# A change to a kernel

A Trainium2 kernel in raw Bass. Each change is traced through the code before it is run; then its result is given, and at the end why.

## The inputs

From the reference program:

~~~python
kernel_name = 'mk_gps_d2_gnn_r8_f0ffe3'
~~~

The reference program's inputs, by name, type and shape:

~~~text
x: float32 [3125, 512]
src: int32 [53125]
dst: int32 [53125]
edge_attr_32: float32 [53125, 32]
edge_attr_4: float32 [53125, 4]
L0_gnn_Wk: float32 [512, 512]
L0_gnn_bk: float32 [512]
L0_gnn_Wq: float32 [512, 512]
L0_gnn_bq: float32 [512]
L0_gnn_Wv: float32 [512, 512]
L0_gnn_bv: float32 [512]
L0_gnn_Wff: float32 [512, 512]
L0_gnn_bff: float32 [512]
L0_mix_qkv_w: float32 [1536, 512]
L0_mix_qkv_b: float32 [1536]
L0_mix_out_w: float32 [512, 512]
L0_mix_out_b: float32 [512]
L0_mix_ln_gamma: float32 [512]
L0_mix_ln_beta: float32 [512]
L0_ffn_Wg: float32 [512, 8]
L0_ffn_bg: float32 [8]
L0_ffn_W1: float32 [8, 512, 256]
L0_ffn_b1: float32 [8, 256]
L0_ffn_W2: float32 [8, 256, 512]
L0_ffn_b2: float32 [8, 512]
L1_gnn_W_pre0: float32 [128, 128]
L1_gnn_b_pre0: float32 [128]
L1_gnn_W_pre1: float32 [128, 128]
L1_gnn_W_nd0: float32 [128, 128]
L1_gnn_b_nd0: float32 [128]
L1_gnn_W_nd1: float32 [128, 128]
L1_gnn_W_g1: float32 [256, 256]
L1_gnn_b_g1: float32 [256]
L1_gnn_W_g2: float32 [256, 256]
L1_gnn_b_g2: float32 [256]
L1_gnn_W_f1: float32 [32, 32]
L1_gnn_W_f2: float32 [32, 512]
L1_gnn_W_s1: float32 [384, 32]
L1_gnn_W_s2: float32 [32, 512]
L1_gnn_W_o0: float32 [128, 128]
L1_gnn_b_o0: float32 [128]
L1_gnn_W_o1: float32 [128, 128]
L1_mix_W_qkv: float32 [1536, 512]
L1_mix_W_proj: float32 [512, 512]
L1_mix_b_proj: float32 [512]
L1_ffn_Wg: float32 [512, 16]
L1_ffn_bg: float32 [16]
L1_ffn_We: float32 [16, 512, 512]
L1_ffn_be: float32 [16, 512]
~~~

## The kernel

This version passes the check below. Parts that the changes do not touch are left out, as marked.

~~~python
from contextlib import ExitStack
import concourse.bass as bass
from concourse import mybir
F32 = mybir.dt.float32
I32 = mybir.dt.int32
I16 = mybir.dt.int16
BF16 = mybir.dt.bfloat16
F16 = mybir.dt.float16
ALU = mybir.AluOpType
ACT = mybir.ActivationFunctionType
AX = mybir.AxisListType.X
RMAX = bass.bass_isa.ReduceOp.max
P = 128
N = 3125
D = 512
NT = -(-N // P)
NP = NT * P
E = 53125
EU = 16
ET = -(-E // (P * EU)) * EU
EB = ET // EU
EH = EU // 2
U = 5
NB = NT // U
H = 8
DH = D // H
KC = D // P
ACCW = D + H
HW = D // 2 + H // 2
# ... lines 30 to 37 left out
HID = 32
STATS = 7
ST = (ET * P + NT * (P - 1)) // P
# ... lines 41 to 55 left out
DW = 3 * P + HID
SW = 3 * P + D
def need(eng, sem, value):
    if isinstance(value, int) and value <= 0:
        return
    eng.wait_ge(sem, value)
# ... lines 62 to 74 left out
class Stage:
    def __init__(self, nc, name):
        self.nc, self.name, self.ctx, self.sems = nc, name, ExitStack(), []
    def __enter__(self):
        self.ctx.__enter__()
        return self
    def __exit__(self, *a):
        if self.sems:
            self.nc.clear_and_free_semaphores(self.sems)
            self.nc.all_engine_barrier()
        return self.ctx.__exit__(*a)
    def sb(self, name, shape, dt=F32):
        return self.ctx.enter_context(self.nc.sbuf_tensor(f"{self.name}_{name}", shape, dt))
    def ps(self, name, shape, dt=F32):
        return self.ctx.enter_context(self.nc.psum_tensor(f"{self.name}_{name}", shape, dt))
    def sem(self, name):
        self.sems.append(self.nc.alloc_semaphore(name=f"{self.name}_{name}"))
        return self.sems[-1]
class Steps:
    def __init__(self, eng, sem, per_pass):
        self.eng, self.sem, self.per_pass, self.base, self.k = eng, sem, per_pass, 0, 0
# ... lines 96 to 104 left out
def norm_factors(vec, s_step, at, keep, tmp, eps=1e-5):
# ... lines 106 to 126 left out
def clear_sums(eng, s_z, zero, acc, width, k):
    rows = acc[1].rearrange("(p r) w -> p (r w)", p=P)
# ... lines 129 to 132 left out
def sort_keys(vec, s_k, s_key, s_cnt, s_member, sort, keep):
# ... lines 134 to 180 left out
    def rows(c):
# ... lines 182 to 204 left out
def front0(nc, io, keep):
    with Stage(nc, "f0") as s:
        sort = keep.sort
        s.sb("tables_tail", [P, 3 * ACCW + 10 * D - NT * D // 2])
        W = s.sb("w", [P, KC, 3 * D])
        bq, bkv = s.sb("bq", [P, KC]), s.sb("bkv", [P, 2, D])
        gamma, beta = s.sb("gamma", [P, KC]), s.sb("beta", [P, KC])
        half, upper = s.sb("half", [P, 2]), s.sb("upper", [P, P])
        ones, zeros = s.sb("ones", [P, P]), s.sb("zeros", [P, D])
        bias, xn, xnT, xhT, rows = keep.tables.bias, keep.tables.xn, keep.tables.xnT, keep.tables.xhT, keep.tables.rows
# ... lines 215 to 218 left out
        sort.groups, sort.zero = s.sb("groups", [P, NT]), s.sb("zero", [P, 1])
# ... lines 220 to 225 left out
        s_w, s_wm = [s.sem(f"weights{k}") for k in range(3)], [s.sem(f"mixer_weights{k}") for k in range(3)]
# ... lines 227 to 251 left out
        with nc.Block() as block:
# ... lines 253 to 500 left out
            def _(act):
# ... lines 502 to 549 left out
                def part(n, k):
# ... lines 551 to 575 left out
            def _(pe):
# ... lines 577 to 646 left out
                def sums(b, last):
# ... lines 648 to 681 left out
def attend0(nc, io, keep):
    with Stage(nc, "s0") as s:
        R, NL, T, VH = 12, 2, 3, H // 2
        MESSAGE, SUM, ADD, LEAD = 7, 8, 9, 4
        G = ST // 4
# ... lines 687 to 690 left out
        kv = s.sb("kv", [P, R, D + ACCW])
        line, ones1 = free[0:1, 5 * D:6 * D].bitcast(BF16).rearrange("p (k n) -> p k n", k=NL), s.sb("ones1", [1, P], BF16)
# ... lines 693 to 709 left out
        def half(t, k):
            return kv[:, t % R, D + HW * k:D + HW * (k + 1)]
        def weights(t, k):
            return half(t, k)[:, D // 2:HW]
        with nc.Block() as block:
            @block.sync
            def _(sp):
# ... lines 717 to 719 left out
                def line_in(q):
                    need(sp, s_bc, q - NL + 1)
                    sp.dma_start(line[:, q % NL, :], lines[q:q + 1, :]).then_inc(s_line[q % NL], 16)
# ... lines 723 to 725 left out
            def _(pool):
# ... lines 727 to 732 left out
                def message(t):
                    pool.wait_ge(s_exp, t // 4 + 1)
                    pool.wait_ge(s_g[t % R], 16 * (t // R + 1))
                    rows = half(t, 0)[:, 0:D // 2].rearrange("p (h d) -> p h d", h=VH)
                    pool.tensor_tensor(rows, rows, weights(t, 0).unsqueeze(2).broadcast_to([P, VH, DH]), ALU.mult).then_inc(s_first, 1)
# ... lines 738 to 745 left out
            def _(vec):
# ... lines 747 to 752 left out
                def product(t):
                    vec.wait_ge(s_g[t % R], 16 * (t // R + 1))
                    vec.wait_ge(s_mm, t + 1)
                    vec.tensor_tensor(kv[:, t % R, 0:D], pq[t % 2][:], kv[:, t % R, 0:D], ALU.mult).then_inc(s_prod, 1)
                def score(t):
                    vec.wait_ge(s_prod, t + 1)
                    need(vec, s_exp, t // 4 - 3)
                    vec.tensor_reduce(scores(t), by_head(kv[:, t % R, 0:D]), AX, ALU.add).then_inc(s_att, 1)
# ... lines 761 to 807 left out
            def _(act):
# ... lines 809 to 843 left out
                def message(t):
                    act.wait_ge(s_exp, t // 4 + 1)
                    act.wait_ge(s_g[t % R], 16 * (t // R + 1))
                    for h in range(VH):
                        rows = half(t, 1)[:, DH * h:DH * (h + 1)]
# ... lines 849 to 868 left out
            def _(pe):
                pe.wait_ge(s_const, 2)
                def spread(q):
                    pe.wait_ge(s_line[q % NL], 16 * (q // NL + 1))
                    need(pe, s_awayT, q)
                    pe.matmul(pd[:], ones1[:], line[:, q % NL, :], start=True, stop=True).then_inc(s_bc, 1)
# ... lines 875 to 887 left out
                def sums(t):
# ... lines 889 to 932 left out
def merge0(nc, io, keep):
    with Stage(nc, "g0") as s:
        W, w_out = s.sb("w", [P, KC, D]), s.sb("w_out", [P, KC, D])
# ... lines 936 to 940 left out
        s_w, s_extra, s_bias, s_res = s.sem("weights"), s.sem("output_biases"), s.sem("bias_sum"), s.sem("with_biases")
# ... lines 942 to 946 left out
        with nc.Block() as block:
# ... lines 948 to 960 left out
            def _(pool):
                pool.dma_start(extra[:, 0, :], io["b_res"][:, :]).then_inc(s_extra, 16)
                pool.dma_start(extra[:, 1, :], io["b_res2"][:, :]).then_inc(s_extra, 16)
                pool.wait_ge(s_extra, 32)
# ... lines 965 to 970 left out
            def _(vec):
                st = Steps(vec, s_st, 2)
                def norm_edges(i, j):
                    n = U * i + j
                    st.begin(n)
                    sums = keep.acc[:, n, :].rearrange("p (k c) -> p k c", k=2)
# ... lines 977 to 1011 left out
            def _(act):
                act.dma_start(w_out[:], io["w_out0"].rearrange("(c p) n -> p c n", p=P)).then_inc(s_w, 16)
                act.dma_start(W[:], io["w_ff"].rearrange("(c p) n -> p c n", p=P)).then_inc(s_w, 16)
# ... lines 1015 to 1039 left out
            def _(pe):
                def sums(i, j):
# ... lines 1042 to 1044 left out
                    head_sums(pe, q[:, j, :], keep.ksum, pn[n % 2]).then_inc(s_pn, 1)
# ... lines 1046 to 1053 left out
                turn_kv(pe, keep.kv, keep.ident, pk[1]).then_inc(s_kv, 1)
# ... lines 1055 to 1094 left out
def gates0(nc, io, keep):
    with Stage(nc, "r0") as s:
# ... lines 1097 to 1105 left out
        place, pick, part = s.sb("place", [P, NT, NX0]), s.sb("pick", [P, 2, NT, NX0]), s.sb("part", [P, 2, NT, NX0])
# ... lines 1107 to 1109 left out
        padded, rows = s.sb("padded", [P, NX0], I32), s.sb("rows", [P, 2, NT], I32)
        pos, row, tile = (s.sb(n, [P, 2, NT]) for n in ("pos", "row", "tile"))
        reached, owner = s.sb("reached", [1, XO, NX0]), s.sb("owner", [1, XO])
        with ExitStack() as early:
            xT = early.enter_context(nc.sbuf_tensor("r0_xT", [P, 2, KC, U * P], F32))
# ... lines 1115 to 1120 left out
        s_w, s_up, s_xn, s_tp, s_xT, s_l, s_lT, s_g, s_e, s_v = (s.sem(n) for n in (
            "weights", "constants", "normed", "transposed", "xT", "logits", "logitsT", "turned", "exps", "steps"))
# ... lines 1123 to 1306 left out
def experts0(nc, io, keep):
    with Stage(nc, "e0") as s:
        FC = QF // P
        RX, RY = 6, 4
        xrow, xT = s.sb("xrow", [P, RX, D]), s.sb("xT", [P, 2, D])
        pre, hid, hT = (s.sb(n, [P, 2, QF]) for n in ("pre", "hid", "hT"))
        y = s.sb("y", [P, RY, D])
        tp, py = ([s.ps(f"{n}{k}", [P, D]) for k in range(2)] for n in ("tp", "py"))
# ... lines 1315 to 1317 left out
        line, junk = s.sb("line", [P, 2, EH, P], I16), s.sb("junk", [P, 2, P])
        go, leads = s.sb("go", [P, 2, ET]), s.sb("leads", [P, ET], I32)
        s_low, s_cnt, s_lead, s_lead_out = (s.sem(n) for n in ("lower", "counts", "lead_steps", "leads_out"))
        s_line = [s.sem(f"line{k}") for k in range(2)]
        s_zero, s_z = s.sem("zero"), s.sem("sums_cleared")
        s_x, s_out = ([s.sem(f"{n}{k}") for k in range(r)] for n, r in (("gathered", RX), ("row_out", RY)))
        s_tp, s_xT, s_h, s_pre, s_hid, s_tg, s_hT, s_mm, s_y = (s.sem(n) for n in (
            "transposed", "xT", "hidden", "biased", "gelus", "gelusT", "hT", "products", "rows"))
        with nc.Block() as block:
            @block.sync
            def _(sp):
# ... lines 1329 to 1331 left out
                for n in range(XS):
# ... lines 1333 to 1336 left out
                    if n == 2 * EB + 1:
                        sp.wait_ge(s_lead, LEAD_STEPS)
                        sp.dma_start(io["lead_ix1"][:, :], leads[:]).then_inc(s_lead_out, 16)
# ... lines 1340 to 1344 left out
            def _(pool):
                pool.memset(zero[:], 0.0).then_inc(s_zero, 1)
                sources = io["src_lines"]
                def lines(b):
                    need(pool, s_cnt, EH * (b - 1))
                    mine = sources[EH * P * b:EH * P * (b + 1)].partition_broadcast(P)
                    pool.dma_start(line[:, b % 2].rearrange("p t n -> p (t n)"), mine).then_inc(s_line[b % 2], 16)
# ... lines 1352 to 1362 left out
            def _(vec):
                expert = []
                def first(n):
# ... lines 1366 to 1369 left out
                    vec.tensor_tensor(pre[:, n % 2, :], ph[n % 2][:, 0:QF], keep.b1[:, expert[n], :], ALU.add).then_inc(s_pre, 1)
# ... lines 1371 to 1382 left out
                for n in range(XS + 2):
# ... lines 1384 to 1391 left out
                    if n == 2 * EB:
                        vec.wait_ge(s_cnt, ET)
                        lead_rows(vec, s_lead, keep.src, count, spare, go, leads)
            @block.scalar
            def _(act):
                def turned(n):
                    act.wait_ge(s_tp, n + 1)
                    need(act, s_h, n - 1)
                    act.activation(xT[:, n % 2, :], tp[n % 2][:], ACT.Copy).then_inc(s_xT, 1)
                def gelu(n):
                    act.wait_ge(s_pre, n + 1)
# ... lines 1403 to 1417 left out
            def _(pe):
# ... lines 1419 to 1450 left out
                for n in range(XS + 2):
                    if n + 1 < XS:
                        turn(n + 1)
                    if n < XS:
                        hidden(n)
                    if 1 <= n <= XS:
# ... lines 1457 to 1462 stand in the diff
        w_pre0, w_pre1, w_nd0, w_nd1 = (s.sb(n, [P, P]) for n in ("w_pre0", "w_pre1", "w_nd0", "w_nd1"))
        w_g1, w_g2 = s.sb("w_g1", [P, 2, 2 * P]), s.sb("w_g2", [P, 2, 2 * P])
        b_g, b_pre0, b_nd0 = s.sb("b_g", [P, 2, 2]), s.sb("b_pre0", [P, 1]), s.sb("b_nd0", [P, P])
        w_s = s.sb("w_s", [P, 2, HID])
        xn = s.sb("xn", [P, U, D])
        xT = s.sb("xT", [P, 2, KC, GN])
        sq, gated = s.sb("sq", [P, 3, GN]), s.sb("gated", [P, 3, GN])
        n1, p0 = s.sb("n1", [P, GN]), s.sb("p0", [P, GN])
        g1, g2 = s.sb("g1", [P, 2, GN]), s.sb("g2", [P, 2, GN])
        srow, drow = s.sb("srow", [P, U, D]), s.sb("drow", [P, U, DW])
        tp = [s.ps(f"tp{k}", [P, D]) for k in range(2)]
        pr = [s.ps(f"pr{k}", [P, D]) for k in range(2)]
        pg = [s.ps(f"pg{k}", [P, D]) for k in range(4)]
        s_w, s_wab = s.sem("weights"), s.sem("folded")
        s_xn, s_res, s_tp, s_xT, s_p0, s_p0T, s_pr, s_drow = (s.sem(n) for n in (
            "normed", "residual", "transposed", "xT", "scalars", "scalarsT", "projections", "destination_rows"))
        s_sq, s_sum, s_n1, s_g1, s_g1T, s_g2, s_g2T, s_x1, s_nd, s_row = (s.sem(n) for n in (
            "squares", "square_sums", "norms", "hidden", "hiddenT", "gates", "gatesT", "gated", "node_rows", "rows"))
        s_xout, s_rout = s.sem("xT_out"), s.sem("rows_out")
        RG = 2 * U
        back, tmp = s.sb("back", [P, RG, D]), s.sb("tmp", [P, 2, U])
        resid = s.sb("resid", [P, 2, NT])
        s_back = [s.sem(f"row_back{k}") for k in range(RG)]
# ... lines 1486 to 1493 stand in the diff
                sp.dma_start(w_s[:, 0], io["w_s1"][0:P, :]).then_inc(s_w, 16)
                sp.dma_start(w_s[:, 1], io["w_s1"][P:2 * P, :]).then_inc(s_w, 16)
# ... lines 1496 to 1498 left out
                by_s = io["srow"].rearrange("(t p) w -> p t w", p=P)
                by_d = io["drow"].rearrange("(t p) w -> p t w", p=P)
                sums = io["acc1"][0][0:NP, :].rearrange("(t p) w -> p t w", p=P)
                def body(i):
                    for j in range(U):
                        sp.wait_ge(s_xT, U * i + j + 1)
                        sp.dma_start(io["xhT"][U * i + j].rearrange("p (c n) -> p c n", c=KC), xT[:, i % 2, :, P * j:P * (j + 1)]).then_inc(s_xout, 16)
                    sp.wait_ge(s_drow, U * (i + 1))
                    sp.dma_start(by_d[:, U * i:U * (i + 1), :], drow[:]).then_inc(s_rout, 16)
# ... lines 1508 to 1516 stand in the diff
            def _(pool):
                def gathers(i):
# ... lines 1519 to 1529 left out
            def _(vec):
# ... lines 1531 to 1534 left out
                    vec.scalar_tensor_tensor(keep.X[:, n, :], back[:, 2 * (n % U) + k, :], keep.gates[:, k, n:n + 1], keep.X[:, n, :],
                                             ALU.mult, ALU.add).then_inc(s_a1 if k else s_a0, 1)
                def factors(i):
# ... lines 1538 to 1545 stand in the diff
                        if 1 <= j <= U:
                            add(n - 1, 1)
                        if j >= 2:
                            vec.wait_ge(s_a1, n - 1)
                            vec.bn_stats(keep.stats[:, n - 2, :], keep.X[:, n - 2, :]).then_inc(s_stats, 1)
                    vec.wait_ge(s_stats, U * (i + 1))
                    norm_factors(vec, s_v, NORM * i, factors(i), tmp)
                def inverse_roots(i):
                    nodes = slice(U * i, U * (i + 1))
# ... lines 1555 to 1566 left out
                def square_sums(i):
                    vec.wait_ge(s_sq, i + 1)
                    vec.tensor_tensor(sq[:, 0, :], sq[:, 0, :], sq[:, 1, :], ALU.add).then_inc(s_sum, 1)
                    vec.wait_ge(s_sum, 2 * i + 1)
                    vec.tensor_tensor(sq[:, 0, :], sq[:, 0, :], sq[:, 2, :], ALU.add).then_inc(s_sum, 1)
                def node_row(i, j):
# ... lines 1573 to 1588 stand in the diff
                        vec.wait_ge(s_v, NORM * (i + 2))
                        normed(i + 1)
                    if i + 2 < NB:
                        back_rows(i + 2)
                    vec.wait_ge(s_g2T, 4 * (i + 1))
                    need(vec, s_nd, U * i)
                    vec.tensor_tensor(gated[:], xT[:, i % 2, 1:4, :], g2[:, 1, :].unsqueeze(1).broadcast_to([P, 3, GN]),
# ... lines 1596 to 1605 left out
            def _(act):
# ... lines 1607 to 1613 left out
                def turned(i):
# ... lines 1615 to 1622 left out
                    act.activation(sq[:], xT[:, i % 2, 1:4, :], ACT.Square).then_inc(s_sq, 1)
# ... lines 1624 to 1640 left out
                def body(i):
# ... lines 1642 to 1652 left out
                    for j in range(U):
                        act.wait_ge(s_pr, U * i + j + 1)
                        act.activation(drow[:, j, :], pr[j % 2][:, 0:DW], ACT.Copy).then_inc(s_drow, 1)
# ... lines 1656 to 1670 left out
            def _(pe):
# ... lines 1672 to 1680 left out
                def scalars(i):
                    pe.wait_ge(s_xT, U * (i + 1))
                    need(pe, s_row, U * i)
                    for h in range(2):
                        pe.matmul(pr[h][:, 0:HW], w_pre0[:], xT[:, i % 2, 0, HW * h:HW * (h + 1)], start=True, stop=True).then_inc(s_p0, 1)
                def hidden(i):
                    need(pe, s_g2T, 4 * i)
                    for k in range(4):
                        f, h = k // 2, k % 2
                        half = slice(HW * h, HW * (h + 1))
                        pe.matmul(pg[k][:, 0:HW], w_g1[:, 0, P * f:P * (f + 1)], xT[:, i % 2, 0, half], start=True, stop=False)
                        if k == 0:
# ... lines 1693 to 1698 stand in the diff
                        if j >= 2:
                            pe.wait_ge(s_drow, n - 1)
                        cols = slice(P * j, P * (j + 1))
                        for c in range(3):
                            pe.matmul(pr[j % 2][:, P * c:P * (c + 1)], xT[:, i % 2, 1 + c, cols], w_pre1[:], start=True, stop=True)
                        pe.matmul(pr[j % 2][:, 3 * P:DW], p0[:, cols], w_s[:, 0, :], start=True, stop=True).then_inc(s_pr, 1)
                def gates(i):
                    pe.wait_ge(s_g1T, 4 * (i + 1))
                    for k in range(4):
                        f, h = k // 2, k % 2
                        half = slice(HW * h, HW * (h + 1))
                        pe.matmul(pg[k][:, 0:HW], w_g2[:, 0, P * f:P * (f + 1)], g1[:, 0, half], start=True, stop=False)
                        pe.matmul(pg[k][:, 0:HW], w_g2[:, 1, P * f:P * (f + 1)], g1[:, 1, half], start=False, stop=True).then_inc(s_g2, 1)
                def sources(i):
                    pe.wait_ge(s_x1, i + 1)
                    pe.wait_ge(s_drow, U * (i + 1))
                    for j in range(U):
# ... lines 1716 to 1718 left out
                        cols = slice(P * j, P * (j + 1))
                        pe.matmul(pr[j % 2][:, 0:P], g2[:, 0, cols], w_nd0[:], start=True, stop=True)
                        for c in range(3):
                            ins = pe.matmul(pr[j % 2][:, P * (c + 1):P * (c + 2)], gated[:, c, cols], w_nd1[:], start=True, stop=True)
# ... lines 1723 to 1729 stand in the diff
                    destinations(i)
                    gates(i)
                    if i + 1 < NB:
                        turns(i + 1)
                    sources(i)
def edges1(nc, io, keep):
    with Stage(nc, "m1") as s:
        S, R, B = 12, 4, 4
# ... lines 1738 to 1746 stand in the diff
        val, kvs = s.sb("val", [P, KC, P + 1]), keep.kv
        ksum, z = s.sb("ksum", [P, KC, H]), key[0:H, 0:P]
# ... lines 1749 to 1757 stand in the diff
        w = s.sb("w", [P, 2, D])
        xs, xd = s.sb("xs", [P, 2, D]), s.sb("xd", [P, 2, 3 * P])
        dot = s.sb("dot", [P, 2, P])
# ... lines 1761 to 1768 stand in the diff
        s_add = [s.sem(f"added{k}") for k in range(R)]
# ... lines 1770 to 1776 stand in the diff
        s_two, s_pq, s_pn, s_po, s_turn, s_kw = (s.sem(n) for n in (
            "ones", "query_products", "head_sums", "output_products", "kv_turned", "folded"))
        s_px, s_q, s_key, s_val, s_kvs, s_kv = (s.sem(n) for n in (
            "mixer_products", "queries", "keys", "values", "kv_sums", "kv"))
# ... lines 1781 to 1792 left out
        with nc.Block() as block:
            @block.sync
            def _(sp):
                def line_in(g):
                    need(sp, s_same, g - G + 1)
                    mine = io["src_lines"][BW * g:BW * (g + 1)].partition_broadcast(P)
                    sp.dma_start(line[:, g % G].rearrange("p t n -> p (t n)"), mine).then_inc(s_line[g % G], 16)
                def attributes(b):
                    need(sp, s_h, EU // B * (b - 1))
                    sp.dma_start(attr[:, b % 2, :], io["attr"][b]).then_inc(s_attr[b % 2], 16)
                def node_in(m, h):
                    if m < NT:
                        need(sp, s_px, PX * (m - 2) + 2)
                    else:
                        sp.wait_ge(s_px, PX * (min(m - 2, NT - 1)) + 2)
# ... lines 1808 to 1832 stand in the diff
            def _(pool):
                def gather(b, k):
                    t = EU * b + k
                    need(pool, s_msg, t - S + 1)
                    need(pool, s_h, 4 * b + k // 4 - 1)
                    for n, row, table in ((0, drow[:, k % SD, :], io["drow"]), (1, srow[:, (EU * b + k) % S, :], io["srow"])):
                        pool.indirect_dma_start(
                            row, None, table,
                            bass.IndirectOffsetOnAxis(ap=ig[:, n, t:t + 1], axis=0),
                        ).then_inc(s_g[t % S], 16)
                def scatter(b, k):
# ... lines 1844 to 1847 left out
                    pool.indirect_dma_start(
                        io["acc1"][k % NACC], bass.IndirectOffsetOnAxis(ap=il[:, t:t + 1], axis=0),
                        out[:, k % R, :], None, compute_op=ALU.add,
                    ).then_inc(s_add[k % R], 16)
                def body(b):
                    for k in range(EU):
                        if there := at(b, k + GATHER):
# ... lines 1855 to 1864 stand in the diff
                scatter(EB - 1, EU - 2)
                scatter(EB - 1, EU - 1)
                for r in range(R):
                    pool.wait_ge(s_add[r], 16 * (ET // R))
            @block.vector
            def _(vec):
                vec.memset(val[:, :, P:P + 1], 1.0).then_inc(s_val, 1)
# ... lines 1872 to 1878 stand in the diff
                vec.wait_ge(s_pre, 2)
                st = Steps(vec, s_st, DV)
                def pair(b, k):
                    vec.wait_ge(s_g[(EU * b + k) % S], 32 * ((EU * b + k) // S + 1))
                    vectors = drow[:, k % SD, 0:3 * P]
                    vec.tensor_tensor(vectors, vectors, srow[:, (EU * b + k) % S, 0:3 * P], ALU.mult).then_inc(s_prod, 1)
# ... lines 1885 to 1949 left out
                def by_heads():
                    vec.wait_ge(s_half, 16)
                    vec.wait_ge(s_two, 2)
                    vec.wait_ge(s_kvs, 2 * NT + 1)
# ... lines 1954 to 1964 left out
                def kv_sums(n, part):
                    chunks, width = (slice(0, 3), 3) if part == 0 else (slice(3, KC), 1)
                    vec.wait_ge(s_px, PX * n + 3 + part)
                    vec.wait_ge(s_kvs, 2 * n + part + 1)
                    vec.tensor_tensor(kvs[:, chunks, :], kvs[:, chunks, :],
                                      px[:, 0:width * (P + 1)].rearrange("p (c n) -> p c n", c=width), ALU.add).then_inc(s_kvs, 1)
                for k in range(B):
                    pair(0, k)
                for k in range(B, PAIR):
                    pair(0, k)
                hidden(0, 0)
                def body(b):
                    for k in range(EU):
# ... lines 1978 to 1983 left out
                for b in range(EB):
                    body(b)
                residual(NT - 1)
# ... lines 1987 to 2003 stand in the diff
                    need(act, s_msg, t - 1)
                    act.activation(xs[:, par, :], srow[:, (EU * b + k) % S, 3 * P:SW], ACT.Copy, scale=sh[:, t, 0:1])
                    for c in range(3):
                        ins = act.activation(xd[:, par, P * c:P * (c + 1)], srow[:, (EU * b + k) % S, P * (4 + c):P * (5 + c)], ACT.Copy,
                                             scale=sh[:, t, 1 + c:2 + c])
# ... lines 2009 to 2029 left out
                def away_from(q, a):
                    if a == 0:
                        act.wait_ge(s_line[q % G], 16 * (q // G + 1))
# ... lines 2033 to 2040 left out
                def rows(b, k):
# ... lines 2042 to 2045 left out
                def mixer(b, k):
                    h, j = slot(b, k)
                    n = kv_node(h)
                    if n is not None and j == 6:
                        act.wait_ge(s_px, PX * n + 2)
                        act.wait_ge(s_val, n + 1)
                        act.activation(val[:, :, 0:P], px[:].rearrange("p (c n) -> p c n", c=KC), ACT.Copy).then_inc(s_val, 1)
# ... lines 2053 to 2093 left out
            def _(pe):
                pe.wait_ge(s_pre, 2)
                def inner(b, k):
# ... lines 2097 to 2100 left out
                    for c in range(3):
                        ins = pe.matmul(pip[:, P * (k % B):P * (k % B + 1)], drow[:, k % SD, P * c:P * (c + 1)], keep.ident[:],
                                        start=c == 0, stop=c == 2)
                    ins.then_inc(s_ip, 1)
                def mixer(b, k):
                    h, j = slot(b, k)
                    n = kv_node(h)
# ... lines 2108 to 2114 stand in the diff
                    if n is not None and j in (4, 5):
                        if j == 4:
                            pe.wait_ge(s_key, n + 1)
                        rows(n, (2 * (j - 4), 2 * (j - 4) + 1), 2 * D)
                    if n is not None and j == 7:
                        pe.wait_ge(s_val, n + 2)
                        for c in range(3):
                            ins = pe.matmul(px[:, (P + 1) * c:(P + 1) * (c + 1)], key[:, P * c:P * (c + 1)], val[:, c, :],
# ... lines 2123 to 2125 left out
                    if n is not None and j == 0:
                        pe.wait_ge(s_kvs, 2 * n + 2)
                        pe.matmul(px[:, 0:P + 1], key[:, 3 * P:D], val[:, 3, :], start=True, stop=True).then_inc(s_px, 1)
                    if h == FOLD and j == 2:
                        pe.wait_ge(s_kv, 2)
                        turn_kv(pe, kvs, keep.ident, px).then_inc(s_turn, 1)
                    if h == FOLD and j >= 4:
                        c = j - 4
                        if c == 0:
                            pe.wait_ge(s_wp, 16)
# ... lines 2136 to 2141 left out
                def rows(n, chunks, first):
# ... lines 2143 to 2147 left out
                def query(n, j):
# ... lines 2149 to 2166 left out
                    elif j == 5:
                        pe.wait_ge(s_rq, n + 1)
                        if n == 0:
                            pe.wait_ge(s_heads, 16)
# ... lines 2171 to 2173 left out
                    elif j in (6, 7):
                        if j == 6:
                            if n == 0:
                                pe.wait_ge(s_extra, 16)
                                pe.wait_ge(s_two, 2)
# ... lines 2179 to 2184 left out
                def hidden(b, k):
# ... lines 2186 to 2188 left out
                    for n in range(B):
                        rows = slice(HID * n, HID * (n + 1))
# ... lines 2191 to 2197 left out
                def weights(b, k):
# ... lines 2199 to 2203 left out
                    pe.matmul(pwf[k % 2][:], hid[turned, par, P:2 * P], w_f2[turned, :], start=True, stop=True).then_inc(s_wm, 1)
                def sums(b, k):
# ... lines 2206 to 2230 left out
def merge1(nc, io, keep):
    with Stage(nc, "g1") as s:
# ... lines 2233 to 2235 left out
        s_w = s.sem("weights")
# ... lines 2237 to 2239 left out
        with nc.Block() as block:
            @block.sync
            def _(sp):
                def body(i):
                    for j in range(U):
                        n = U * i + j
                        need(sp, s_ta, n - U + 1)
                        rows = bass.ds(n * P, P)
                        sp.dma_start(a0[:, j, :], io["acc1"][0][rows, :]).then_inc(s_in[j], 16)
                        sp.dma_start(a1[:, j, :], io["acc1"][1][rows, :]).then_inc(s_in[j], 16)
# ... lines 2250 to 2318 left out
def route1(nc, io, keep):
    with Stage(nc, "r1") as s:
        xn, xT = s.sb("xn", [P, U, D]), s.sb("xT", [P, U, D])
        sums = s.sb("sums", [P, NT, KC])
        wg, bg, order = s.sb("wg", [P, KC, NX1]), s.sb("bg", [P, NX1]), s.sb("order", [P, NX1])
# ... lines 2324 to 2326 left out
        s_w, s_f, s_xn, s_tp, s_xT, s_sum, s_mean, s_l, s_st, s_e = (s.sem(n) for n in (
            "weights", "valid_factors", "normed", "transposed", "xT", "sums", "mean", "logits", "steps", "exps"))
        s_out = [s.sem(f"xT_out{j}") for j in range(U)]
        with nc.Block() as block:
            @block.sync
            def _(sp):
# ... lines 2333 to 2335 left out
                def body(i):
                    for j in range(U):
                        sp.wait_ge(s_xT, U * i + j + 1)
                        sp.dma_start(io["xhT"][U * i + j], xT[:, j, :]).then_inc(s_out[j], 16)
# ... lines 2340 to 2343 left out
            def _(act):
                def body(i):
                    for j in range(U):
# ... lines 2347 to 2350 left out
                        act.activation(xT[:, j, :], tp[j % 2][:], ACT.Copy).then_inc(s_xT, 1)
# ... lines 2352 to 2355 left out
            def _(vec):
                vec.tensor_tensor(keep.rstd[:], keep.rstd[:], keep.valid[:], ALU.mult).then_inc(s_f, 1)
                vec.wait_ge(s_f, 1)
                def body(i):
# ... lines 2360 to 2364 left out
                    for j in range(U):
                        n = U * i + j
                        vec.wait_ge(s_xT, n + 1)
                        vec.tensor_reduce(sums[:, n, :], xT[:, j, :].rearrange("p (c n) -> p c n", c=KC), AX, ALU.add).then_inc(s_sum, 1)
# ... lines 2369 to 2416 left out
def linear1(nc, io, keep):
    with Stage(nc, "l1") as s:
        W, be = s.sb("w", [P, KC, D]), s.sb("be", [P, D])
        xT, y, out = s.sb("xT", [P, U, D]), s.sb("y", [P, U, D]), s.sb("out", [P, U, D])
        pout = [s.ps(f"pout{k}", [P, D]) for k in range(U)]
        s_w, s_mm, s_y, s_o = s.sem("weights"), s.sem("products"), s.sem("biased"), s.sem("rows")
        s_x = [s.sem(f"xT_in{j}") for j in range(U)]
        s_out = [s.sem(f"out{j}") for j in range(U)]
        with nc.Block() as block:
            @block.sync
            def _(sp):
                e = sp.value_load(keep.expert[0:1, 0:1], min_val=0, max_val=NX1 - 1)
                sp.dma_start(W[:], io["we"][bass.ds(e, 1)].rearrange("a (c p) n -> p (a c) n", p=P)).then_inc(s_w, 16)
                sp.dma_start(be[:], io["be"][bass.ds(e, 1)].rearrange("a n -> (a n)").partition_broadcast(P)).then_inc(s_w, 16)
                def body(i):
                    for j in range(U):
                        n = U * i + j
                        need(sp, s_mm, n - U + 1)
                        sp.dma_start(xT[:, j, :], io["xhT"][n]).then_inc(s_x[j], 16)
# ... lines 2436 to 2463 left out
            def _(act):
                def body(i):
                    for j in range(U):
                        n = U * i + j
                        act.wait_ge(s_o, n + 1)
                        rows = N - P * (NT - 1) if last_tile(n) else P
                        act.dma_start(io["out"][bass.ds(P * n, rows), :], out[0:rows, j, :]).then_inc(s_out[j], 16)
# ... lines 2471 to 2473 left out
class Kept:
    pass
def program(nc, io, stop=99):
    with Stage(nc, "keep") as s:
        keep = Kept()
        keep.acc = s.sb("x", [P, NT, ACCW])
        keep.X = keep.acc[:, :, 0:D]
        keep.ident = s.sb("ident", [P, P])
        keep.stats = s.sb("stats", [P, NT, 6])
        keep.mean, keep.rstd, keep.rstd2 = (s.sb(n, [P, NT]) for n in ("mean", "rstd", "rstd2"))
        keep.valid = s.sb("valid", [P, NT])
        keep.src = s.sb("src", [P, ET])
        todo = [stop]
        def run(stage, *more):
            todo[0] -= 1
            if todo[0] >= 0:
                stage(nc, io, keep, *more)
        with Stage(nc, "keep0") as s0:
            keep.kv, keep.ksum = s0.sb("kv", [P, KC, P]), s0.sb("ksum", [P, KC, P])
            keep.slot, keep.loc, keep.owner = s0.sb("slot", [P, ST, 2], I32), s0.sb("loc", [P, ST]), s0.sb("owner", [1, ST], I32)
            keep.sort = Kept()
            with ExitStack() as early:
                keep.sort.rec = early.enter_context(nc.sbuf_tensor("sort_rec", [P, ET, 2], I32))
                keep.sort.key, keep.sort.idx, keep.sort.hi, keep.sort.lane = (
                    early.enter_context(nc.sbuf_tensor(f"sort_{n}", [P, ET], I32)) for n in ("key", "idx", "hi", "lane"))
                keep.sort.group, keep.sort.pos = (early.enter_context(nc.sbuf_tensor(f"sort_{n}", [P, ET], F32)) for n in ("group", "pos"))
            keep.free = s0.sb("free", [P, ST * H])
            with Stage(nc, "queries") as s1:
# ... lines 2502 to 2507 left out
                with ExitStack() as early:
                    keep.tables.bias, keep.tables.xn, keep.tables.xnT, keep.tables.xhT, keep.tables.rows = (
                        early.enter_context(nc.sbuf_tensor(f"tables_{n}", [P, k, w], F32)) for n, k, w in (
                            ("bias", 3, D), ("xn", 2, D), ("xnT", 3, D), ("xhT", 2, D), ("rows", 3, ACCW)))
                keep.Qlow = s1.sb("q_low", [P, NT, D], BF16)
                run(front0)
                run(attend0)
            run(merge0)
        run(norm_rows, "n0")
        with Stage(nc, "routes") as s1:
            keep.gates, keep.pos = s1.sb("gates", [P, 2, NT]), s1.sb("pos", [P, 2, NT], I32)
            with Stage(nc, "keep2") as s2:
                keep.w1, keep.w2 = s2.sb("w1", [P, NX0, KC, QF]), s2.sb("w2", [P, NX0, QF // P, D])
                keep.b1, keep.b2 = s2.sb("b1", [P, NX0, QF]), s2.sb("b2", [P, NX0, D])
# ... lines 2522 to 2532 stand in the diff
            run(route1)
            run(linear1)
        return keep
def layouts(a, np):
    f = np.float32
    pad = ET * P - E
# ... lines 2539 to 2546 left out
    order = np.concatenate([np.arange(P), (P + np.arange(D - P).reshape(P, 3).T).reshape(-1)])
# ... lines 2548 to 2623 left out
def tensors(nc, arrays):
    io = {name: nc.dram_tensor(f"in_{name}", v.shape, mybir.dt.from_np(v.dtype), kind="ExternalInput").ap()
          for name, v in arrays.items()}
    for name, shape in SCRATCH.items():
        io[name] = nc.dram_tensor(f"mid_{name}", shape, F32, kind="Internal").ap()
    io["acc1"] = [nc.dram_tensor(f"mid_acc1{k}", [ACCR, D], F32, kind="Internal").ap() for k in range(NACC)]
    io["loc_l"] = nc.dram_tensor("mid_loc_l", [ST, P], BF16, kind="Internal").ap()
    io["slots"] = nc.dram_tensor("mid_slots", [P * ST, 2], I32, kind="Internal").ap()
    io["lead_ix1"] = nc.dram_tensor("mid_lead_ix1", [P, ET], I32, kind="Internal").ap()
# ... lines 2633 to 2644 left out
~~~

## The check

Each version is built for the chip and then run in the instruction-level simulator with its race detector on. The run must end, and the outputs must be finite and agree with the reference within bounds. A version can fail by a data race, a semaphore race, a deadlock, NaN or inf, wrong values, a read of memory that it has not written, or a refusal by the build. The simulator fills memory that was never written with NaN and refuses most reads of bytes that still belong to an earlier tile.

## Change 1, to the kernel above

~~~diff
--- before.py
+++ after.py
@@ -1457,6 +1457,16 @@
                         turn_hidden(n - 1)
                     if n >= 2:
                         output(n - 2)
+def allocate_ahead(nc, s):
+    a = Kept()
+    a.w_c, a.w_s2, a.w_f2, a.w_f1 = s.sb("w_c", [P, HID]), s.sb("w_s2", [P, D]), s.sb("w_f2", [P, D]), s.sb("w_f1", [P, HID])
+    a.sh, a.W = s.sb("sh", [P, ET, 4]), s.sb("w_mix", [P, KC, 3 * D])
+    a.ig, a.il = s.sb("ig", [P, 2, ET], I32), s.sb("il", [P, ET], I32)
+    a.line, a.attr = s.sb("line", [P, 4, 4, P], I16), s.sb("attr", [P, 2, D])
+    a.s_w, a.s_mixw, a.s_ix, a.s_sums = (nc.alloc_semaphore(name=f"ahead_{n}") for n in (
+        "edge_weights", "mixer_weights", "indices", "sums_begun"))
+    a.sems = [a.s_w, a.s_mixw, a.s_ix, a.s_sums]
+    return a
 def tables1(nc, io, keep):
     with Stage(nc, "t1") as s:
         GN, HW = U * P, U * P // 2
@@ -1486,8 +1496,9 @@
         s_a0, s_a1, s_stats, s_v, s_r = (s.sem(n) for n in (
             "first_added", "second_added", "stats", "norm_steps", "roots"))
         NORM = STATS + 3
-        ROUT = 64
+        ROUT = 48
         LOADS = 11
+        ahead = keep.ahead
         with nc.Block() as block:
             @block.sync
             def _(sp):
@@ -1508,9 +1519,27 @@
                     sp.dma_start(by_s[:, U * i:U * (i + 1), 0:3 * P], drow[:, :, 0:3 * P]).then_inc(s_rout, 16)
                     sp.wait_ge(s_row, U * (i + 1))
                     sp.dma_start(by_s[:, U * i:U * (i + 1), 3 * P:SW], srow[:]).then_inc(s_rout, 16)
-                    sp.dma_start(sums[:, U * i:U * (i + 1), :], srow[:]).then_inc(s_rout, 16)
+                    sp.dma_start(sums[:, U * i:U * (i + 1), :], srow[:]).then_inc(ahead.s_sums, 16)
+                def edge_weights(k):
+                    if k == 0:
+                        sp.dma_start(ahead.ig[:].rearrange("p k t -> p (k t)"), io["gather_ix"][:, :]).then_inc(ahead.s_ix, 16)
+                        sp.dma_start(ahead.il[:], io["lead_ix1"][:, :]).then_inc(ahead.s_ix, 16)
+                        sp.dma_start(ahead.w_c[:], io["w_s1"][2 * P:3 * P, :]).then_inc(ahead.s_w, 16)
+                        sp.dma_start(ahead.sh[:], io["sh"].rearrange("p (t k) -> p t k", k=4)).then_inc(ahead.s_w, 16)
+                    elif k == 1:
+                        for n in range(4):
+                            rows = slice(HID * n, HID * (n + 1))
+                            sp.dma_start(ahead.w_s2[rows, :], io["w_s2"][:, :]).then_inc(ahead.s_w, 16)
+                            sp.dma_start(ahead.w_f2[rows, :], io["w_f2"][:, :]).then_inc(ahead.s_w, 16)
+                            sp.dma_start(ahead.w_f1[rows, :], io["w_f1"][:, :]).then_inc(ahead.s_w, 16)
+                    elif k == 2:
+                        sp.dma_start(ahead.W[:], io["w_mix1"].rearrange("(c p) n -> p c n", p=P)).then_inc(ahead.s_mixw, 16)
                 for i in range(NB):
                     body(i)
+                    edge_weights(i - 1)
+                sp.wait_ge(ahead.s_ix, 32)
+                sp.wait_ge(ahead.s_w, 224)
+                sp.wait_ge(ahead.s_mixw, 16)
                 sp.wait_ge(s_xout, 16 * NT)
                 sp.wait_ge(s_rout, ROUT * NB)
             @block.gpsimd
@@ -1538,8 +1567,10 @@
                     g, nodes = Kept(), slice(U * i, U * (i + 1))
                     g.stats, g.mean, g.rstd = keep.stats[:, nodes, :], keep.mean[:, nodes], keep.rstd[:, nodes]
                     return g
-                def back_rows(i):
+                def back_rows(i, between=None):
                     for j in range(U + 2):
+                        if j == 4 and between:
+                            between(0)
                         n = U * i + j
                         if j < U:
                             add(n, 0)
@@ -1573,16 +1604,16 @@
                     vec.wait_ge(s_nd, U * i + j + 1)
                     if j == 0:
                         need(vec, s_rout, ROUT * i)
+                        need(vec, ahead.s_sums, 16 * i)
                     vec.tensor_tensor(srow[:, j, 0:P], pr[j % 2][:, 0:P], b_nd0[:], ALU.add)
                     vec.tensor_copy(srow[:, j, P:D], pr[j % 2][:, P:D]).then_inc(s_row, 1)
                 back_rows(0)
                 inverse_roots(0)
                 vec.wait_ge(s_v, NORM)
                 normed(0)
-                back_rows(1)
                 vec.wait_ge(s_w, 16 * LOADS)
                 vec.tensor_tensor(w_s[:, 0, :], w_s[:, 0, :], w_s[:, 1, :], ALU.add).then_inc(s_wab, 1)
-                square_sums(0)
+                back_rows(1, square_sums)
                 inverse_roots(1)
                 def body(i):
                     if i + 1 < NB:
@@ -1693,6 +1724,7 @@
                             pe.wait_ge(s_n1, i + 1)
                         pe.matmul(pg[k][:, 0:HW], w_g1[:, 1, P * f:P * (f + 1)], n1[:, half], start=False, stop=True).then_inc(s_g1, 1)
                 def destinations(i):
+                    pe.wait_ge(s_wab, 1)
                     pe.wait_ge(s_p0T, 2 * (i + 1))
                     for j in range(U):
                         n = U * i + j
@@ -1723,7 +1755,6 @@
                         ins.then_inc(s_nd, 1)
                 turns(0)
                 pe.wait_ge(s_w, 16 * LOADS)
-                pe.wait_ge(s_wab, 1)
                 for i in range(NB):
                     scalars(i)
                     hidden(i)
@@ -1738,9 +1769,11 @@
         SD = EH
         GATHER, PAIR = 10, 8
         BW = B * P
-        w_c, w_s2, w_f2 = s.sb("w_c", [P, HID]), s.sb("w_s2", [P, D]), s.sb("w_f2", [P, D])
-        sh = s.sb("sh", [P, ET, 4])
-        W, half = s.sb("w_mix", [P, KC, 3 * D]), s.sb("half", [P, 2])
+        ahead = keep.ahead
+        s.sems += ahead.sems
+        w_c, w_s2, w_f2, w_f1, sh, W, ig, il, line, attr = (
+            ahead.w_c, ahead.w_s2, ahead.w_f2, ahead.w_f1, ahead.sh, ahead.W, ahead.ig, ahead.il, ahead.line, ahead.attr)
+        half = s.sb("half", [P, 2])
         G, DH2 = 4, D // 2
         SLOTS, FOLD = EU // 2, NT + 1
         xT, q, key = s.sb("xT", [P, 2, D]), s.sb("q", [P, D]), s.sb("key", [P, D])
@@ -1749,9 +1782,6 @@
         two, extra = s.sb("two", [2, P]), s.sb("extra", [2, D])
         w_p, kvw, kvT = W[:, :, D:2 * D], W[:, :, 2 * D:3 * D], key
         heads = val[:].rearrange("p c n -> p (c n)")[0:H, 0:D]
-        ig, il = s.sb("ig", [P, 2, ET], I32), s.sb("il", [P, ET], I32)
-        w_f1, attr = s.sb("w_f1", [P, HID]), s.sb("attr", [P, 2, D])
-        line = s.sb("line", [P, G, B, P], I16)
         srow, drow = s.sb("srow", [P, S, SW]), s.sb("drow", [P, SD, DW])
         ipT, near = s.sb("ipT", [P, BW]), s.sb("near", [P, P])
         soft, hid = s.sb("soft", [P, 2 * P]), s.sb("hid", [P, 2, 2 * P])
@@ -1761,8 +1791,7 @@
         msg, same, out = s.sb("msg", [P, 2, D]), s.sb("same", [P, 2, B, P]), s.sb("out", [P, R, D])
         pip, ph, pm, px = s.ps("pip", [P, D]), s.ps("ph", [P, 2 * P]), s.ps("pm", [P, D]), s.ps("px", [P, D])
         pws, pwf = ([s.ps(f"{n}{k}", [P, D]) for k in range(2)] for n in ("pws", "pwf"))
-        s_w, s_pre = s.sem("weights"), s.sem("prepared")
-        s_ig, s_il = s.sem("gather_ix"), s.sem("lead_ix")
+        s_pre = s.sem("prepared")
         s_line, s_attr = ([s.sem(f"{n}{g}") for g in range(r)] for n, r in (("line", G), ("attributes", 2)))
         s_x = [s.sem(f"xT_in{k}") for k in range(2)]
         s_g = [s.sem(f"gathered{k}") for k in range(S)]
@@ -1770,7 +1799,7 @@
         s_prod, s_ip, s_ipT, s_h, s_soft, s_hid, s_wm, s_wf, s_w2, s_xs, s_st, s_away, s_same, s_msg, s_seg, s_row = (s.sem(n) for n in (
             "pair_products", "inner", "innerT", "hidden_sums", "soft_steps", "hidden", "weight_products", "factors", "edge_weights", "scaled",
             "steps", "distances", "same", "messages", "sums", "rows"))
-        s_mixw, s_half, s_extra, s_wp, s_heads = (s.sem(n) for n in ("mixer_weights", "half", "output_biases", "output_weights", "heads"))
+        s_half, s_extra, s_wp, s_heads = (s.sem(n) for n in ("half", "output_biases", "output_weights", "heads"))
         s_kvT, s_kvw, s_zq, s_rq, s_ps, s_qd, s_x1 = (s.sem(n) for n in (
             "kvT", "folded_weights", "normalizers", "inverses", "inverses_spread", "queries_divided", "x"))
         s_near = s.sem("receiver_sums")
@@ -1808,25 +1837,23 @@
                         need(sp, s_pq, m - 2 - NT + 1)
                     n, cols = m % NT, slice(DH2 * h, DH2 * (h + 1))
                     sp.dma_start(xT[:, m % 2, cols], io["xhT"][n][:, cols]).then_inc(s_x[m % 2], 16)
-                sp.dma_start(ig[:].rearrange("p k t -> p (k t)"), io["gather_ix"][:, :]).then_inc(s_ig, 16)
-                sp.dma_start(il[:], io["lead_ix1"][:, :]).then_inc(s_il, 16)
-                groups, ahead = ET // B, SLOTS // B
+                groups, per_slot = ET // B, SLOTS // B
                 for g in range(groups + G):
                     if g < groups:
                         line_in(g)
                         if g == 0:
                             attributes(0)
-                    h, part = g // ahead - 1, g % ahead
+                    h, part = g // per_slot - 1, g % per_slot
                     if kv_node(h) is not None:
                         node_in(kv_node(h), part)
                     if q_node(h) is not None:
                         node_in(NT + q_node(h), part)
                     if g % 4 == 3 and g // 4 + 1 < EB:
                         attributes(g // 4 + 1)
-                    if g == ahead * (NT + 2) + 1:
+                    if g == per_slot * (NT + 2) + 1:
                         sp.wait_ge(s_px, PX * (NT - 1) + 1)
                         sp.dma_start(w_p, io["w_proj"].rearrange("(c p) n -> p c n", p=P)).then_inc(s_wp, 16)
-                    if g == ahead * (NT + 3) + 1:
+                    if g == per_slot * (NT + 3) + 1:
                         sp.wait_ge(s_px, PX * NT)
                         sp.dma_start(heads, io["heads"][:, :]).then_inc(s_heads, 16)
             @block.gpsimd
@@ -1855,10 +1882,10 @@
                             gather(*there)
                         if there := at(b, k - 3):
                             scatter(*there)
-                pool.wait_ge(s_ig, 16)
+                pool.wait_ge(ahead.s_ix, 32)
                 for k in range(GATHER):
                     gather(0, k)
-                pool.wait_ge(s_il, 16)
+                pool.wait_ge(ahead.s_sums, 16 * NB)
                 for b in range(EB):
                     body(b)
                 scatter(EB - 1, EU - 3)
@@ -1872,7 +1899,7 @@
                 vec.memset(two[:], 1.0).then_inc(s_two, 1)
                 vec.memset(ksum[:], 0.0).then_inc(s_two, 1)
                 vec.memset(kvs[:], 0.0).then_inc(s_kvs, 1)
-                vec.wait_ge(s_w, 224)
+                vec.wait_ge(ahead.s_w, 224)
                 vec.tensor_scalar(w_c[:], w_c[:], 1.0 / 3.0, None, ALU.mult).then_inc(s_pre, 1)
                 w_dot = w_f2[:, 3 * P:D]
                 vec.tensor_scalar(w_dot, w_dot, 3.0 ** -0.5, None, ALU.mult).then_inc(s_pre, 1)
@@ -1987,17 +2014,10 @@
                 vec.wait_ge(s_x1, NT)
             @block.scalar
             def _(act):
-                act.dma_start(w_c[:], io["w_s1"][2 * P:3 * P, :]).then_inc(s_w, 16)
-                for n in range(4):
-                    act.dma_start(w_s2[HID * n:HID * (n + 1), :], io["w_s2"][:, :]).then_inc(s_w, 16)
-                    act.dma_start(w_f2[HID * n:HID * (n + 1), :], io["w_f2"][:, :]).then_inc(s_w, 16)
-                    act.dma_start(w_f1[HID * n:HID * (n + 1), :], io["w_f1"][:, :]).then_inc(s_w, 16)
-                act.dma_start(sh[:], io["sh"].rearrange("p (t k) -> p t k", k=4)).then_inc(s_w, 16)
-                act.dma_start(W[:], io["w_mix1"].rearrange("(c p) n -> p c n", p=P)).then_inc(s_mixw, 16)
                 act.dma_start(half[:], io["half"][:, :]).then_inc(s_half, 16)
                 act.dma_start(extra[:], io["b_out1"][:, :]).then_inc(s_extra, 16)
                 act.preload_act_table_set("natural_log_exp_and_others")
-                act.wait_ge(s_w, 224)
+                act.wait_ge(ahead.s_w, 224)
                 def scaled(b, k):
                     t, par = EU * b + k, k % 2
                     act.wait_ge(s_g[(EU * b + k) % S], 32 * ((EU * b + k) // S + 1))
@@ -2108,7 +2128,7 @@
                     if n is not None and j in (1, 2):
                         if j == 1:
                             if n == 0:
-                                pe.wait_ge(s_mixw, 16)
+                                pe.wait_ge(ahead.s_mixw, 16)
                             pe.wait_ge(s_x[n % 2], 32 * (n // 2 + 1))
                             need(pe, s_kvs, 2 * n + 1 if n else 0)
                         rows(n, (2 * (j - 1), 2 * (j - 1) + 1), D)
@@ -2522,11 +2542,13 @@
                 keep.token_of, keep.expert_of = s2.sb("token_of", [P, XS], I32), s2.sb("expert_of", [1, XO], I32)
                 run(gates0)
                 run(experts0)
-            run(tables1)
-        with Stage(nc, "keep3") as s3:
-            keep.kv = s3.sb("kv", [P, KC, P + 1])
-            run(edges1)
-            run(merge1)
+            with Stage(nc, "ahead") as s2:
+                keep.ahead = allocate_ahead(nc, s2)
+                run(tables1)
+                with Stage(nc, "keep3") as s3:
+                    keep.kv = s3.sb("kv", [P, KC, P + 1])
+                    run(edges1)
+                    run(merge1)
         run(norm_rows, "n2")
         with Stage(nc, "keep4") as s4:
             keep.gate, keep.expert = s4.sb("gate", [P, 1]), s4.sb("expert", [P, 1], I32)
~~~

### Trace

1. Hunks in order.
 - `allocate_ahead`: ten SBUF tiles and four semaphores (`s_w`, `s_mixw`, `s_ix`, `s_sums`), listed in `a.sems`.
 - tables1 constants: `ROUT` goes from 64 to 48 and `ahead` is bound.
 - tables1 sync: the `sums` DMA increments `ahead.s_sums`; `edge_weights(k)` loads are added, with three end waits.
 - tables1 vector: `back_rows` gains `between`; `node_row` waits `s_sums`; `square_sums(0)` moves inside `back_rows(1)`.
 - tables1 tensor: the `s_wab` wait moves into `destinations`.
 - edges1 allocations: ten tiles come from `ahead`; `s_w`, `s_ig`, `s_il` and `s_mixw` are dropped; `s.sems += ahead.sems`.
 - edges1 sync: the index loads are gone and the local `ahead` becomes `per_slot`.
 - edges1 gpsimd, vector, scalar and tensor: waits renamed, and scatters gated on `s_sums >= 16 * NB`.
 - program: an "ahead" stage wraps tables1, edges1 and merge1.

2. Constants: NT = 25, U = 5, NB = 5, ET = 416, EB = 26, DW = 416, SW = 896.

3. Load counts. `edge_weights(i - 1)` runs with k = -1, 0, 1, 2, 3. k=0 gives two increments of `s_ix` (32) and two of `s_w` (32); k=1 gives 12 of `s_w` (192), making 224; k=2 gives `s_mixw` 16. The sync waits are 32, 224 and 16. All agree, and each tile lands before tables1 ends. `lead_ix1` is written by experts0 from `leads`; the final wait on `s_lead_out` is in left-out lines that this diff does not alter.

4. Space in tables1, bytes per partition.
 - keep: 52000 + 512 + 600 + 300 + 100 + 1664 = 55176. Routes: 400.
 - ahead: 128 + 2048 + 2048 + 128 + 6656 + 24576 + 3328 + 1664 + 4096 + 4096 = 48768. Running total: 104344.
 - tables1: four weights 2048, `w_g1`/`w_g2` 4096, biases 532, `w_s` 256, `xn` 10240, `xT` 20480, `sq` and `gated` 15360, `n1` and `p0` 5120, `g1` and `g2` 10240, `srow` 10240, `drow` 8320, `back` 20480, `tmp` 40, `resid` 200 = 107652.
 - Sum: 211996. The Trainium skill's SBUF page gives 224 KiB less 16 KiB, which is about 208 KiB. About 800 bytes remain. Rounding the small tiles up to 32 bytes costs about 260, so it fits, narrowly.

5. Space in edges1: 104344 + 2064 (`keep.kv`) + 8 + 4096 + 2048 + 2048 + 2064 + 128 + 512 + 2048 + 43008 + 13312 + 2048 + 512 + 1024 + 2048 + 4096 + 4096 + 3072 + 1024 + 4096 + 4096 + 8192 = 209984. It fits.

6. `ROUT`. A body increments `s_rout` for `by_d`, `by_s` 0:3P and `by_s` 3P:SW, which is 48. The fourth store goes to `s_sums`. `node_row(i, 0)` waits `s_rout >= 48 * i` and `s_sums >= 16 * i`, so overwriting `srow` at i=1 waits for 16 and at i=4 for 64. Inside the loop no `sums` DMA is in flight when the next begins, since the next needs `s_row`, which `node_row` raises only after its `s_sums` wait. The partial-completion mixing warned of for shared semaphores does not arise.

7. `w_s`. The vector engine rewrites `w_s[:, 0]` and raises `s_wab`. The printed reader is `destinations`, `p0[:, cols], w_s[:, 0, :]`, and it now waits `s_wab` first. `scalars` and `hidden` read `w_pre0`, `w_g1`, `xT` and `n1`. Closed.

8. Does `square_sums(0)` at j == 4 of `back_rows(1)` deadlock? It needs `s_sq >= 1` from scalar `turned(0)`, which needs the turns of `normed(0)`, issued earlier on vector. `s_sum` goes 1, 2 as before. The adds for tile rows 5 to 7 and the first add for tile row 8 precede it and need pool gathers for a ten-slot ring, where `back_rows(0)` has already finished adding. No printed line makes the turning depend on `back_rows(1)`. Closed on printed lines.

9. Last trip of the `sums` store. At i=4, sync issues `sp.dma_start(sums[...], srow[:]).then_inc(ahead.s_sums, 16)`, bringing the semaphore to 80. Who waits for 80 inside tables1? The vector wait reaches 64. Sync ends with `s_ix`, `s_w`, `s_mixw`, `s_xout >= 400` and `s_rout >= 240`. The last `s_rout` increment belongs to the `by_s` store issued before this one, so it says nothing about it. Before the change, the `64 * NB` wait covered it.

10. Does the stage exit close it? `__exit__` clears `s.sems` and calls `all_engine_barrier()`. A barrier orders engines, while the DMA page says the ordering available is the completion semaphore and that DMAs on different queues are unordered. The DMA still reads t1 `srow`, whose SBUF is then released.

11. Who takes those bytes? Offsets from the shared base after `ahead`: t1 `srow` starts at 107652 - 240 - 20480 - 8320 - 10240 = 68372 and ends at 78612. In edges1: `keep.kv` ends at 2064, `half` 2072, `xT` 6168, `q` 8216, `key` 10264, `val` 12328, `ksum` 12456, `two` 12968, `extra` 15016, `srow` 58024, `drow` 71336, `ipT` 73384, `near` 73896, `soft` 74920, `hid` 76968, `w` 81064. `drow` slots are 1664 bytes: slot 6 is 68008..69672 and slot 7 is 69672..71336. Both lie over t1 `srow`, and so do `ipT`, `near`, `soft`, `hid` and part of `w`. Small alignment padding does not remove an overlap of this size.

12. Do the writers wait? Pool runs `pool.wait_ge(ahead.s_ix, 32)`, already met, then `gather(0, k)` for k = 0..9. At k=6 the needs are `s_msg` at 6 - 12 + 1 = -5 and `s_h` at 0 + 1 - 1 = 0, both skipped. The gather writes `drow[:, 6, :]` with no wait on `s_sums`. `pool.wait_ge(ahead.s_sums, 16 * NB)` comes only after all ten gathers are issued. It protects the scatters into `acc1[0]` in DRAM, not the SBUF source. So the store's read of t1 `srow` and the gather's write are unordered.

13. Remaining places. In edges1, `w_c` is scaled after `ahead.s_w` 224, the DMAs having landed in tables1. `s.sems += ahead.sems` clears `s_sums` at edges1's end, after pool waited for 80. `line` and `attr` keep their own semaphores. `per_slot` replaces every printed use of the old integer `ahead`. No other fault appears.

14. Forecast: the last `sums` DMA outlives tables1 with its source in released SBUF, and edges1's early gathers to `drow` slots 6 and 7 overwrite those bytes unordered. A race detector should report this before any value difference. The remaining doubt is whether the block or stage exit in the builder also settles outstanding DMAs.

Verdict before the run: it fails with a data race (chance of passing: 20 in 100).

### Result

The version failed with a data race.

~~~text
RaceCondition: Single-core race (core 0)
WRITE(m1_drow) without proper synchronization with prior op READ(t1_srow) that updates ahead_sums_begun to 80, but this WRITE only waited on ahead_sums_begun >= 64 since its last clear or decrement (962 increments before that are not counted). Both are SDMA packets (numbered per (queue, engine) ring, over the whole run, in the order their producers registered them): prior is packets on HWDGE queue of SP (qSPDynamicHW) engines 0,1,2,3,4,5,6,7,8,9,10,11,12,13,14,15 (#553 on engine 0); current is packets on SWDGE queue 0 (qPoolDynamic) engines 0,1,2,3,4,5,6,7,8,9,10,11,12,13,14,15 (#1031 on engin [cut]
Prior Instruction I-44352 :  SP DMACopy out=[dt.float32@mid_acc10_set+1310720:[[512, 128], [65536, 5], [1, 512]]] in=[dt.float32@t1_srow_set:[[2560, 128], [512, 5], [1, 512]]] queue=qSPDynamicHW mode=Copy oob_is_err=True cce_op=AluOpType.bypass single_packet=False ant_dge_precooked=True  update:S[ahead_sums_begun]+=16
Current Instruction I-46381 :  PL DMACopy out=[dt.float32@m1_drow_set+2496:[[3328, 128], [1, 416]]] in=[dt.float32@mid_drow_set:[[416, 3200], [1, 416]], dt.int32@ahead_ig_set+6:[[832, 128], [1, 1]], R[Pool_last_index_46379]] queue=qPoolDynamic mode=Copy oob_is_err=True cce_op=AluOpType.bypass single_packet=False ant_dge_precooked=False  update:S[m1_gathered6]+=16
~~~

## Trying a fix

Steps 9 to 12 found this fault: I-44352 is the fifth `sums` store, taking `ahead_sums_begun` to 80, and I-46381 is `gather(0, 6)`. A repair can see 80 before `t1_srow` is released; a wait at sync's end covers every later tile there, not only `drow`.

~~~diff
--- before.py
+++ after.py
@@ -1541,4 +1541,5 @@
                 sp.wait_ge(ahead.s_w, 224)
                 sp.wait_ge(ahead.s_mixw, 16)
+                sp.wait_ge(ahead.s_sums, 16 * NB)
                 sp.wait_ge(s_xout, 16 * NT)
                 sp.wait_ge(s_rout, ROUT * NB)
~~~

Five stores give 5 * 16 = 80, so the wait is met and cannot deadlock. The stage exit then orders every edges1 writer after it, whichever tile lies over `t1_srow`. No space or count changes; the wait before the scatters stays and is already met. The run had reached edges1, so tables1 is largely tested. The remaining risk is a second fault later in edges1 or merge1 that this one hid. Chance of passing: 88 in 100.

The patched version passed the check.

The run confirms that the wait for 80 removes the race and that no second fault shows in the check; the patched version was not run on a chip. It cures the fault but adds more order than needed: all of edges1, the first ten gathers included, now starts after the last `sums` store. Moving Pool's wait ahead of `gather(0, k)` would keep more overlap, if the other writers over those bytes follow the gathers, which rests on left-out lines.

## Why change 1 failed

The deciding rule is the Trainium skill's DMA page: nothing orders DMAs across engines, and the ordering a kernel author has is the completion semaphore, so a DMA on Pool's queue that depends on a store on SP's must be issued behind a wait that shows the store complete. Within one ring a later packet's write does come after an earlier packet's read. Here the store is on SP's queue and the gather on Pool's, so the read of `t1_srow` has no such order before the write. Before the change `ROUT = 64` made sync wait for 64 * 5 = 320, this store included; with 48 the total of 240 leaves it out.

A chip could therefore put gathered data into `acc1[0]` rows of tiles 20 and 21, whose part of t1 `srow` lies under `drow` slots 6 and 7 (not run).

The trace in hindsight. Steps 9 to 12 decided it, and their offsets hold on a recount.

The result settles step 14's doubt: block and stage exit did not order the outstanding DMA. It also settles step 4's narrow space total, since the build went through. Steps 3 and 8 rested partly on left-out lines (the `s_lead_out` wait, the pool gathers and the turning). The patched version still has the early `square_sums(0)` of step 8, so that is no fault in the check. Step 13 named no second fault, and the patched version showed none.

To carry over. When a DMA's completion moves to a new semaphore and the old end-of-stage total shrinks, check that its last increment is awaited before any write to its source's freed bytes that is not otherwise ordered after the DMA's read, and before any read of what it stored. Compare byte ranges with the next stage's earliest writes, because a wait placed after those writes, or, for a store on SP's queue that no engine has waited for, as here, an engine barrier, does not cover them.
